# A change to a kernel

A Trainium2 kernel in raw Bass. Each change is traced through the code before it is run; then its result is given, and at the end why.

## The inputs

From the reference program:

~~~python
kernel_name = 'mk_perceiver_d1_seqx_r2_6fbb17'
~~~

The reference program's inputs, by name, type and shape:

~~~text
x: float32 [4, 128, 512]
ctx_1024: float32 [4, 2048, 512]
L0_xattn_w_proj: float32 [512, 512]
L0_xattn_b_proj: float32 [512]
L0_attn_norm_w: float32 [512]
L0_attn_W_in: float32 [512, 192]
L0_attn_b_in: float32 [192]
L0_attn_W_x: float32 [64, 64]
L0_attn_b_x: float32 [64]
L0_attn_W_dt: float32 [64, 64]
L0_attn_b_dt: float32 [64]
L0_attn_W_out: float32 [64, 512]
L0_attn_b_out: float32 [512]
L0_ffn_gate_w: float32 [8, 512]
L0_ffn_gate_bias: float32 [8]
L0_ffn_w1: float32 [8, 512, 512]
L0_ffn_w3: float32 [8, 512, 512]
L0_ffn_w2: float32 [8, 512, 512]
L0_ffn_sw1: float32 [1024, 512]
L0_ffn_sw3: float32 [1024, 512]
L0_ffn_sw2: float32 [512, 1024]
~~~

## The kernel

This version passes the check below. Parts that the changes do not touch are left out, as marked.

~~~python
import concourse.bass as bass
from concourse import mybir
import numpy as np
F32 = mybir.dt.float32
I32 = mybir.dt.int32
F16 = mybir.dt.float16
U32 = mybir.dt.uint32
ALU = mybir.AluOpType
ACT = mybir.ActivationFunctionType
AX = mybir.AxisListType
P = 128
B = 4
D = 512
C = D // P
S = 2048
J = S // P
HD = 32
HG = P // HD
G = B * C
T = B * P
ST = 64
E = 8
K_TOP = 2
HS = J // 2
MB = HG * HG
KS = 3 * HD
KM = KS + 2
SC = float(HD) ** -0.5
EPS = 1e-5
WS = 16.0
NB = K_TOP * T // P + E - 1
NV = NB - E
ROWS = 1
STAGES = ([("shared", 0, it) for it in range(C)] + [("shared", 1, 0)] + [("block", k, 0) for k in range(NB)]
          + [("shared", 1, it) for it in range(1, C)])
FRONT = C + 1
STAGE_OF = {(kind, a, it): n for n, (kind, a, it) in enumerate(STAGES)}
def stage_of_block(k):
    return STAGE_OF["block", k, 0]
def seq_of_block(k):
    return 1 if k == 0 else k + 2
def seq_of_stage(n):
    kind, a, _ = STAGES[n]
    return seq_of_block(a) if kind == "block" else 2 * a
def home_of(q):
    return {0: 0, 1: 1, 2: 2}.get(q, (q - 1) % 2)
def splits_at(n):
    kind, k, it = STAGES[n]
    if kind == "shared":
        return {1: [(1, 0)], 2: [(1, 1), (2, 0)], 3: [(2, 1), (1, 2), (2, 2)], 4: [(3, 0)]}.get(n, [])
    return ([(seq_of_block(k + 1), m) for m in (1, 2) if k < NB - 1]
            + [(seq_of_block(k + 2), 0) for _ in range(1) if k + 2 < NB])
def build_program(nc, t, out):
    sb = nc.alloc_sbuf_tensor
    scoped = []
    def temp(name, shape, dt):
        h = nc.sbuf_tensor(name, shape, dt)
        scoped.append(h)
        return h.__enter__()
# ... lines 60 to 64 left out
    yg = big
    xr = wproj.bitcast(F16)
    wide = wproj.bitcast(F16).rearrange("p n (a z c) -> p n a z c", a=HG, z=2)
    zw, q0 = wide[:, 0:2, :, :, :], wide[:, 2:4, :, :, :]
    win = sb("win", [P, C, 4 * ST], F32)
    normw = sb("normw", [P, C], F32)
    biases = sb("biases", [P, 2, D], F32)
# ... lines 72 to 75 left out
    eps = sb("eps", [P, 2], F32)
# ... lines 77 to 81 left out
    one = sb("one", [P, P], F32)
    trih = sb("trih", [P, 2, P], F16)
    idf = sb("idf", [P, P], F32)
    idh = sb("idh", [P, P], F16)
# ... lines 86 to 94 left out
    r1 = sb("r1", [P, 3, B], F32)
# ... lines 96 to 105 left out
    kt = temp("kt", [P, 2, HG, S // 4], F32)
    kh = temp("kh", [P, 2, HG, S // 4], F16)
    kl = temp("kl", [P, 2, HG, S // 4], F16)
    kstk = temp("kstk", [KM, 2, HG, HG, S // 4], F16)
    third = wst[0:KM, 1, :, :, :].rearrange("p m c n -> p (m c n)").bitcast(F16)[:, 0:HG * S]
    stacks = [kstk[:, 0, :, :, :], kstk[:, 1, :, :, :],
              third.rearrange("p (q a s) -> p q a s", q=HG, a=HG)]
    v = temp("v", [P, 2, J, P], F32)
    pt = temp("pt", [P, 4, 2, HG, P], F32)
# ... lines 115 to 117 left out
    q2 = temp("q2", [KM, 2, HG, P], F16)
# ... lines 119 to 121 left out
    ones = temp("ones", [P, HD], F32)
# ... lines 123 to 152 left out
    xs_rows = nc.dram_tensor("xs_rows", (NB * P, 2 * D), F16, kind="Internal").ap()
    ys_rows = nc.dram_tensor("ys_rows", (NB * P, D), F32, kind="Internal").ap()
    xg, ye = x[:, 0:3, :].bitcast(F16), xn[:, 0:2, :]
    sil = win[:, :, :].rearrange("p (h c) n -> p h (c n)", h=2)
    bank = nc.alloc_psum_tensor("bank", [P, 8, 512], F32)
    def half_bank(n):
        return bank[:, n, :].bitcast(F16)
    sem = nc.alloc_semaphore
    consts = sem("consts_loaded")
    x_in = sem("x_loaded")
    x0_in = sem("x_first_batch_loaded")
    id_in = sem("identity_loaded")
    ones_in = sem("ones_rows_loaded")
    kt_in = [sem("kt_loaded_0"), sem("kt_loaded_1")]
    v_in = [sem("v_loaded_0"), sem("v_loaded_1")]
    k_rep = [[sem(f"k_stacked_{q}_{h}") for h in range(2)] for q in range(3)]
    split_hi = sem("split_hi")
    split_lo = sem("split_lo")
    lo_dve = sem("split_lo_by_vector")
    ones_set = sem("ones_set")
# ... lines 173 to 180 left out
    xs_lo = sem("queries_low")
    wide_hi = sem("wide_queries_high")
    wide_lo = sem("wide_queries_low")
    wq_ready = sem("wide_queries_transposed")
    wq_done = sem("wide_queries_copied")
    qT_ready = sem("queries_transposed")
    q1_done = sem("queries_copied")
    sh_ready = sem("shifted_transposed")
    q2_done = sem("shifted_copied")
    m_ready = sem("max_ring_filled")
    m_taken = sem("max_ring_taken")
    mx_step = sem("max_step")
    st_done = sem("scores_ready")
    exp_done = sem("exp_done")
# ... lines 195 to 229 left out
    one_set = sem("constants_set")
# ... lines 231 to 261 left out
    MAXIMA = (range(4, 8), range(8, 12), range(12, MB), range(0, 4))
    def block_of(k):
        h, k = divmod(k, 2 * HG)
        return k // 2, 2 * h + k % 2
    def queries_of(j):
        q = xn[:, :, :].rearrange("p b (c n) -> p (b c) n", c=C)[:, j, :].rearrange("p (a d) -> p a d", a=HG)
        return q, xs[:, j % 2, :, :]
    def maxima_in(i, p):
        j = i + 1 + p // 3
        return [(j, k) for k in MAXIMA[p] if j < G]
    def scores_in(i, p):
        return [n for n in (HS * i + 2 * p + 2, HS * i + 2 * p + 3) if n < HS * G]
    CONSTS = [(bproj[:, :], "bproj"), (bout[:, :], "bout"), (wproj[:, :, :], "wproj"), (win[:, :, :], "win"),
# ... lines 275 to 278 left out
    def stack_rows(eng, j, h, src, rows):
        for row in rows:
            for q in (2 * h, 2 * h + 1):
                eng.dma_start(stacks[j % 3][row:row + HD, q, :, :],
                              src[q * HD:(q + 1) * HD, j % 2, :, :]).then_inc(k_rep[j % 3][h], 16)
    @blk.sync
    def _(sp):
        def load_k(j):
            if j >= 2:
                sp.wait_ge(lo_dve, 2 if j < 4 else 3)
                if j > 2:
                    sp.wait_ge(split_lo, j - 2)
            sp.dma_start(kt[:, j % 2, :, :], t["keysT"][j]).then_inc(kt_in[j % 2], 16)
        def load_v(j):
            if j >= 2:
                sp.wait_ge(pv_done, HS * (j - 1))
            sp.dma_start(v[:, j % 2, :, :], t["vals"][j]).then_inc(v_in[j % 2], 16)
        def copies(j, h, src, rows):
            stack_rows(sp, j, h, src, rows)
        def stack(j, h):
            sp.wait_ge(split_hi, 2 * j + 2)
            if j >= 3:
                sp.wait_ge(st_done, HS * (j - 3) + HS // 2 * (h + 1))
            copies(j, h, kh, (0, 2 * HD))
            if j > 0:
                sp.wait_ge(split_lo, j)
            if j in (0, 2):
                sp.wait_ge(lo_dve, 2 if j == 0 else 3)
            copies(j, h, kl, (HD,))
        sp.dma_start(x[:, 0, :], t["x"][:, 0, :]).then_inc(x0_in, 16)
        load_k(0)
        sp.dma_start(idh[:, :], t["idh"]).then_inc(id_in, 16)
        load_k(1)
        sp.dma_start(kstk[KS:KM, :, :, :, :].rearrange("k b q a s -> k (b q a s)"),
                     t["ones"].rearrange("k b a s -> k (b a s)")).then_inc(ones_in, 16)
        sp.dma_start(third[KS:KM, :], t["ones"][:, 0, :, :].rearrange("k a s -> k (a s)")).then_inc(ones_in, 16)
        stack(0, 0)
        stack(0, 1)
        load_k(2)
        stack(1, 0)
        load_v(0)
        stack(1, 1)
        load_k(3)
        sp.dma_start(x[:, 1:B, :], t["x"][:, 1:B, :]).then_inc(x_in, 16)
        stack(2, 0)
        load_v(1)
        stack(2, 1)
        load_v(2)
        stack(3, 0)
        load_k(4)
        stack(3, 1)
        for i in range(G):
            if 0 < i < G - 4:
                load_k(i + 4)
            if 1 < i < G - 1:
                load_v(i + 1)
            if i == G - 4:
                for dst, name in CONSTS:
                    sp.dma_start(dst, t[name]).then_inc(consts, 16)
            if i in (G - 3, G - 2):
                for m in ((0,), (1, 2))[i - G + 3]:
                    sp.dma_start(wst[:, 0, m, :, :], t["ffw"][0, m]).then_inc(w_in[0][m], 16)
            if 0 < i < G - 3:
                stack(i + 3, 0)
# ... lines 343 to 349 left out
        def load_w(q, m, expert):
            sp.wait_ge(w_lo[m], q - 1)
            sp.dma_start(wst[:, q % 2, m, :, :], t["ffw"][expert, m]).then_inc(w_in[q % 2][m], 16)
# ... lines 353 to 362 left out
        def expert_of(k):
            return 2 + k if k < E else over[k - E] + 2
# ... lines 365 to 369 left out
        for b in range(B):
            sp.wait_ge(x3_done, b + 1)
            sp.dma_start(out[b], x1[:, b, :]).then_inc(stored, 16)
        sp.wait_ge(stored, 16 * B)
    NC = 16 * len(CONSTS)
    @blk.scalar
    def _(act):
        def split_keys(j, h):
            heads = slice(h * HG // 2, (h + 1) * HG // 2)
            if h == 0:
                act.wait_ge(kt_in[j % 2], 16 * (j // 2 + 1))
                if j >= 2:
                    for half in range(2):
                        act.wait_ge(k_rep[(j - 2) % 3][half], 16 * 6 * ((j - 2) // 3 + 1))
                    if j - 2 < ROWS:
                        act.wait_ge(m_ready, MB * (j - 1))
            act.activation(kh[:, j % 2, heads, :].rearrange("p a s -> p (a s)"),
                           kt[:, j % 2, heads, :].rearrange("p a s -> p (a s)"), ACT.Copy).then_inc(split_hi, 1)
        def root(ready, count, b0, b1):
            act.wait_ge(ready, count)
            act.activation(lnv[:, 0, b0:b1], mv[:, b0:b1, 1], ACT.Sqrt, bias=eps[:, 0:1]).then_inc(roots, 1)
        def wide_high(j):
            q, _ = queries_of(j)
            act.wait_ge(xn_done, 1)
            if j >= 2:
                act.wait_ge(wq_ready, j - 1)
            act.activation(zw[:, j % 2, :, 0, :].rearrange("p a (r d) -> p a r d", r=HG),
                           q.unsqueeze(2).broadcast_to([P, HG, HG, HD]), ACT.Copy).then_inc(wide_hi, 1)
        def take_wide(j):
            if j >= 2:
                act.wait_ge(m_ready, MB * (j - 1))
            act.wait_ge(wq_ready, j + 1)
            for half in range(2):
                act.activation(q0[:, j % 2, 2 * half:2 * half + 2, :, :].rearrange("k a z t -> k (a z t)"),
                               half_bank(6 + (j + 1) % 2)[:, 512 * half:512 * half + 512], ACT.Copy).then_inc(wq_done, 1)
        def take_queries(j):
            if j < ROWS:
                take_wide(j)
                return
            act.wait_ge(qT_ready, j - ROWS + 1)
            if j >= 2:
                act.wait_ge(m_ready, MB * (j - 1))
            act.activation(q1[:, j % 2, :, :], half_bank(6 + (j + 1) % 2)[0:KS, 512:1024]
                           .rearrange("k (a t) -> k a t", a=HG), ACT.Copy).then_inc(q1_done, 1)
        def take_shifted(j):
            act.wait_ge(sh_ready, j + 1)
            if j >= 2:
                act.wait_ge(st_done, HS * (j - 1))
            act.activation(q2[:, j % 2, :, :], half_bank(6 + j % 2)[0:KM, 512:1024]
                           .rearrange("k (a t) -> k a t", a=HG), ACT.Copy).then_inc(q2_done, 1)
        def queries_high(j):
            q, z = queries_of(j)
            act.wait_ge(xn_done, j // C + 1)
            if j >= 2:
                act.wait_ge(sh_ready, j - 1)
            act.activation(z[:, :, 0:2 * HD].rearrange("p a (r d) -> p a r d", r=2),
                           q.unsqueeze(2).broadcast_to([P, HG, 2, HD]), ACT.Copy).then_inc(xs_hi, 1)
        def exponent(n):
            act.wait_ge(st_done, n + 1)
            if n >= 4:
                act.wait_ge(pv_done, n - 3)
                act.wait_ge(add_done, n - 3)
            act.activation(pt[:, n % 4, :, :, :].rearrange("p j a t -> p (j a t)"),
                           bank[:, 2 * (n % 2):2 * (n % 2) + 2, :].rearrange("p j n -> p (j n)"),
                           ACT.Exp, scale=SC).then_inc(exp_done, 1)
        act.wait_ge(eps_set, 2)
        act.activation(r1[:, 0, 0:2], eps[:, :], ACT.Sqrt)
        root(ln1_var, 1, 0, 1)
        wide_high(0)
        for h in range(2):
            split_keys(0, h)
        take_queries(0)
        queries_high(0)
        queries_high(1)
        for h in range(2):
            split_keys(1, h)
        take_queries(1)
        act.activation(r1[:, 1, 0:2], eps[:, :], ACT.Exp)
        take_shifted(0)
        for n in range(2):
            exponent(n)
            split_keys(2, n)
        queries_high(2)
        def split_first(m):
            act.wait_ge(w_in[0][m], 16)
            if m == 0:
                act.wait_ge(split_lo, G - 1)
                for j in (G - 2, G - 1):
                    for half in range(2):
                        act.wait_ge(k_rep[j % 3][half], 16 * 6 * (j // 3 + 1))
            act.activation(ws[:, 0, 0, m, :, :].rearrange("p c n -> p (c n)"),
                           wst[:, 0, m, :, :].rearrange("p c n -> p (c n)"), ACT.Copy, scale=WS).then_inc(w_hi[m], 1)
        for i in range(G):
            for p in range(HS // 2):
# ... lines 464 to 466 left out
                    split_first(0)
                if p == 1 and i + 2 < G:
                    take_queries(i + 2)
                if p in ((2, 3) if i < 3 else (0, 1)) and i + 3 < G:
                    split_keys(i + 3, p % 2)
                if p == 2 and i + 1 < G:
                    take_shifted(i + 1)
# ... lines 474 to 479 left out
        def split_high(q, m):
            act.wait_ge(w_in[q % 2][m], 16 * (q // 2 + 1))
            if q >= 3:
                before = C - 1 if q == 3 else stage_of_block(q - 4)
                act.wait_ge((a_ready, b_ready, down_done)[m], before + 1)
            act.activation(ws[:, home_of(q), 0, m, :, :].rearrange("p c n -> p (c n)"),
                           wst[:, q % 2, m, :, :].rearrange("p c n -> p (c n)"), ACT.Copy, scale=WS)\
                .then_inc(w_hi[m], 1)
        def copy_high(b):
            act.wait_ge(h3T_ready, b + 1)
            act.activation(xh[:, :, b * P:(b + 1) * P], bank[:, b, :].rearrange("p (c n) -> p c n", c=C),
                           ACT.Copy).then_inc(xh_done, 1)
        def copy_normed(b):
            act.wait_ge(hnT_ready, b + 1)
            act.activation(hnT[:, :, b * P:(b + 1) * P], bank[:, 4 + b, :].rearrange("p (c n) -> p c n", c=C),
                           ACT.Copy).then_inc(hnT_act, 1)
# ... lines 496 to 526 left out
        def silu(n):
            act.wait_ge(a_ready, n + 1)
            if n >= 2:
                act.wait_ge(mul_done, n - 1)
            act.activation(sil[:, n % 2, :], bank[:, 6 if n == 1 else 4, :], ACT.Silu, scale=1.0 / WS)\
                .then_inc(sil_done, 1)
        def hidden_high(n):
            act.wait_ge(mul_done, n + 1)
            if n >= 2:
                act.wait_ge(down_done, n - 1)
            act.activation(hh[:, n % 2, :], hf[:, n % 2, :], ACT.Copy).then_inc(h_hi, 1)
        def copy_out(k):
            act.wait_ge(down_done, stage_of_block(k) + 1)
            if k >= 2:
                act.wait_ge(y_st[k % 2], 16 * (k // 2))
            act.activation(ye[:, k % 2, :], bank[:, 7, :], ACT.Copy, scale=1.0 / WS).then_inc(ye_done, 1)
# ... lines 543 to 553 left out
    def _(pool):
        def split_keys(j, a):
            if a % 2 == 0:
                pool.wait_ge(split_hi, 2 * j + a // 2 + 1)
            low = pool.tensor_tensor(kl[:, j % 2, a, :], kt[:, j % 2, a, :], kh[:, j % 2, a, :], ALU.subtract)
            if a == HG - 1:
                low.then_inc(split_lo, 1)
        pool.memset(eps[:, 0:1], EPS).then_inc(eps_set, 1)
        pool.memset(eps[:, 1:2], EPS * 1e-8).then_inc(eps_set, 1)
        pool.memset(ones[:, :], 1.0).then_inc(ones_set, 1)
        pool.memset(one[:, :], 1.0).then_inc(one_set, 1)
        pool.memset(trih[:, 1, :], 1.0).then_inc(one_set, 1)
        def queries_low(j):
            q, z = queries_of(j)
            pool.wait_ge(xs_hi, j + 1)
            pool.tensor_tensor(z[:, :, 2 * HD:KS], q, z[:, :, 0:HD], ALU.subtract).then_inc(xs_lo, 1)
        queries_low(0)
        queries_low(1)
        for a in range(HG):
            split_keys(1, a)
        queries_low(2)
        def pair_sum(n):
            pool.wait_ge(exp_done, n + 1)
            if n >= 4:
                pool.wait_ge(den_done, n - 3)
            pool.tensor_tensor(ps2[:, n % 4, :, :], pt[:, n % 4, 0, :, :], pt[:, n % 4, 1, :, :], ALU.add)\
                .then_inc(add_done, 1)
        def add_bias(b):
            pool.wait_ge(xn_done, B)
            pool.wait_ge(consts, NC)
            pool.tensor_tensor(x[:, b, :], x[:, b, :], bproj[:, :], ALU.add).then_inc(xb_done, 1)
        for i in range(G - 1):
            for hs in range(HS):
                pair_sum(HS * i + hs)
                if i == 0 and hs == 1:
                    for a in (2, 3):
                        split_keys(2, a)
                late = 2 * (i < 3)
                if hs in (3 + late, 5 + late) and i + 3 < G:
                    for a in ((0, 1) if hs == 3 + late else (2, 3)):
                        split_keys(i + 3, a)
# ... lines 595 to 608 left out
        def load_x(k):
            if k >= 3:
                pool.wait_ge(xt_ready, k - 2)
            pool.dma_start(xg[:, k % 3, :], xs_rows[k * P:(k + 1) * P, :]).then_inc(xg_in[k % 3], 16)
        def store_y(k):
            pool.wait_ge(ye_done, k + 1)
            pool.dma_start(ys_rows[k * P:(k + 1) * P, :], ye[:, k % 2, :]).then_inc(y_st[k % 2], 16)
# ... lines 616 to 638 left out
    def _(dve):
        links = [0]
        def link(ins):
            links[0] += 1
            ins.then_inc(chain, 1)
            dve.wait_ge(chain, links[0])
        def stats(src, b, done):
            link(dve.bn_stats(st6[:, b, :], src[:, b, :]))
            dve.bn_aggr(mv[:, b, :], st6[:, b, :]).then_inc(done, 1)
        def take_max(j, k):
            a, q = block_of(k)
            dve.wait_ge(m_ready, MB * j + k + 1)
            dve.tensor_reduce(mx[:, a, q:q + 1], bank[:, 4 + k % 2, :], AX.X, ALU.max).then_inc(m_taken, 1)
        def shift(j):
            dve.wait_ge(m_taken, MB * (j + 1))
            z = xs[:, j % 2, :, :]
            dve.tensor_reduce(z[:, :, KS:KS + 1], mx[:, :, :], AX.X, ALU.max, negate=True).then_inc(mx_step, 1)
            dve.tensor_reduce(negm[:, :, 0:1], mx[:, :, :], AX.X, ALU.max, negate=True).then_inc(mx_step, 1)
            dve.wait_ge(mx_step, 4 * j + 1)
            dve.tensor_reduce(negm[:, :, 1:2], z[:, :, KS:KS + 1], AX.X, ALU.max, negate=True).then_inc(mx_step, 1)
            dve.wait_ge(mx_step, 4 * j + 3)
            with nc.allow_low_precision(reason="the sum of two terms is exact and rounded once"):
                dve.tensor_reduce(z[:, :, KS + 1:KM], negm[:, :, :], AX.X, ALU.add).then_inc(mx_step, 1)
        def invert(i):
            dve.wait_ge(den_done, HS * (i + 1))
            if i > 0:
                dve.wait_ge(o_free, i)
            dve.reciprocal(rden[:, :], bank[:, 6 + i % 2, P:2 * P]).then_inc(o_rd, 1)
        def divide(i):
            dve.wait_ge(o_rd, i + 1)
            dve.tensor_tensor(ao[:, i, :], bank[:, 6 + i % 2, 0:P], rden[:, :], ALU.mult).then_inc(o_free, 1)
        def first_norm(b0, b1):
            for b in range(b0, b1):
                stats(x, b, ln1_var)
        def first_normed(b):
            dve.tensor_scalar(xn[:, b, :], x[:, b, :], mv[:, b, 0:1], lnv[:, 2, b:b + 1], ALU.subtract,
                              ALU.mult).then_inc(xn_done, 1)
        dve.wait_ge(x0_in, 16)
        first_norm(0, 1)
        def low_parts(j, h):
            dve.wait_ge(split_hi, 2 * j + h + 1)
            heads = slice(2 * h, 2 * h + 2)
            dve.tensor_tensor(kl[:, j % 2, heads, :], kt[:, j % 2, heads, :], kh[:, j % 2, heads, :], ALU.subtract)\
                .then_inc(lo_dve, 1)
        dve.wait_ge(roots, 1)
        link(dve.reciprocal(lnv[:, 2, 0:1], lnv[:, 0, 0:1]))
        first_normed(0)
        dve.wait_ge(xn_done, 1)
        dve.wait_ge(wide_hi, 1)
        dve.tensor_tensor(zw[:, 0, :, 1, :].rearrange("p a (r d) -> p a r d", r=HG),
                          queries_of(0)[0].unsqueeze(2).broadcast_to([P, HG, HG, HD]),
                          zw[:, 0, :, 0, :].rearrange("p a (r d) -> p a r d", r=HG), ALU.subtract).then_inc(wide_lo, 1)
        low_parts(0, 0)
        low_parts(0, 1)
        for k in range(0, MB, 2):
            a, q = block_of(k)
            dve.wait_ge(m_ready, k + 2)
            pair = 2 * (k // 2 % 3)
            dve.tensor_reduce(mx[:, a, q:q + 2], bank[:, pair:pair + 2, :], AX.X, ALU.max).then_inc(m_taken, 2)
        shift(0)
        for j, k in maxima_in(-1, 3):
            take_max(j, k)
        def scale_win():
            dve.wait_ge(consts, NC)
            for c in range(C):
                dve.tensor_scalar(win[:, c, :], win[:, c, :], normw[:, c:c + 1], None, ALU.mult)\
                    .then_inc(win_done, 1)
        def split_low(q, m):
            dve.wait_ge(w_hi[m], q + 1)
            dve.scalar_tensor_tensor(ws[:, home_of(q), 1, m, :, :].rearrange("p c n -> p (c n)"),
                                     wst[:, q % 2, m, :, :].rearrange("p c n -> p (c n)"), WS,
                                     ws[:, home_of(q), 0, m, :, :].rearrange("p c n -> p (c n)"),
                                     ALU.mult, ALU.subtract).then_inc(w_lo[m], 1)
        def make_constants():
            dve.wait_ge(one_set, 2)
            dve.tensor_scalar(starts[:, :], iota[:, :], float(P), None, ALU.mult)
            link(dve.tensor_tensor_scan(upper[:, :], one[:, :], idf[:, :], 0.0, ALU.mult, ALU.add))
            dve.tensor_tensor(trih[:, 0, :], upper[:, :], idf[:, :], ALU.subtract).then_inc(tri_done, 1)
            link(dve.tensor_copy(gwh[:, :, 0:E], gwt[:, :, :]))
            dve.tensor_tensor(gwh[:, :, E:2 * E], gwt[:, :, :], gwh[:, :, 0:E], ALU.subtract).then_inc(gw_split, 1)
        def pair_sum(n):
            dve.wait_ge(add_done, n)
            dve.wait_ge(exp_done, n + 1)
            dve.wait_ge(den_done, n - 3)
            dve.tensor_tensor(ps2[:, n % 4, :, :], pt[:, n % 4, 0, :, :], pt[:, n % 4, 1, :, :], ALU.add)\
                .then_inc(add_done, 1)
        for i in range(G):
            for p in range(HS // 2):
# ... lines 727 to 746 left out
                    scale_win()
                if i == G - 1 and p == 1:
                    make_constants()
                if p == 0 and i == 0:
                    low_parts(2, 0)
        invert(G - 1)
        divide(G - 1)
        split_low(0, 0)
# ... lines 755 to 787 left out
        def third_norm(b):
            dve.wait_ge(roots, 11 + b)
            link(dve.reciprocal(lnv[:, 2, b:b + 1], lnv[:, 0, b:b + 1]))
            dve.tensor_scalar(xn[:, b, :], x2[:, b, :], mv[:, b, 0:1], lnv[:, 2, b:b + 1], ALU.subtract,
                              ALU.mult).then_inc(h3_done, 1)
        def split_tokens(b):
            dve.wait_ge(xh_done, b + 1)
            dve.tensor_tensor(xl[:, :, b * P:(b + 1) * P], bank[:, b, :].rearrange("p (c n) -> p c n", c=C),
                              xh[:, :, b * P:(b + 1) * P], ALU.subtract).then_inc(xl_done, 1)
# ... lines 797 to 812 left out
        def over_e(col):
            return r1[:, col, :].unsqueeze(2).broadcast_to([P, B, E])
# ... lines 815 to 835 left out
            def per_token(row):
                return row.unsqueeze(1).broadcast_to([P, B, E])
# ... lines 838 to 864 left out
        def gated(n):
            dve.wait_ge(sil_done, n + 1)
            dve.wait_ge(b_ready, n + 1)
            dve.scalar_tensor_tensor(hf[:, n % 2, :], bank[:, 7 if n == 1 else 5, :], 1.0 / WS, sil[:, n % 2, :],
                                     ALU.mult, ALU.mult).then_inc(mul_done, 1)
        def hidden_low(n):
            dve.wait_ge(h_hi, n + 1)
            dve.tensor_tensor(hl[:, n % 2, :], hf[:, n % 2, :], hh[:, n % 2, :], ALU.subtract).then_inc(h_lo, 1)
        def slots(k):
            dve.wait_ge(xt_ready, k + 1)
            if k >= 2:
                dve.wait_ge(b_ready, stage_of_block(k - 2) + 1)
            dve.tensor_copy(xt[:, k % 2, :, :], half_bank(6).rearrange("p (c n) -> p c n", c=2 * C)).then_inc(xt_done, 1)
        choose_experts()
        def combine(b):
            dve.wait_ge(yg_in[b], 16 * K_TOP)
            link(dve.scalar_tensor_tensor(x2[:, b, :], yg[:, K_TOP * b, :], gk[:, 0, b:b + 1], x2[:, b, :], ALU.mult,
                                          ALU.add))
            link(dve.scalar_tensor_tensor(x2[:, b, :], yg[:, K_TOP * b + 1, :], gk[:, 1, b:b + 1], x2[:, b, :],
                                          ALU.mult, ALU.add))
        def finish(b):
            dve.wait_ge(y_ready, b + 1)
            dve.scalar_tensor_tensor(x1[:, b, :], bank[:, b, :], 1.0 / WS, x2[:, b, :], ALU.mult, ALU.add)\
                .then_inc(x3_done, 1)
# ... lines 889 to 915 left out
        finish(B - 1)
    @blk.tensor
    def _(pe):
        def wide_queries(j):
            pe.wait_ge(wide_lo, j + 1)
            for n in range(2 * HG):
                mm = pe.transpose(half_bank(6 + (j + 1) % 2)[:, n * P:(n + 1) * P], zw[:, j % 2, n // 2, n % 2, :],
                                  idh[:, :])
            mm.then_inc(wq_ready, 1)
        def queries(j):
            if j < ROWS:
                wide_queries(j)
                return
            pe.wait_ge(xs_lo, j + 1)
            if j >= 3:
                pe.wait_ge(o_free, j - 2)
            for a in range(HG):
                mm = pe.transpose(half_bank(6 + (j + 1) % 2)[0:KS, 512 + a * P:512 + (a + 1) * P],
                                  xs[:, j % 2, a, 0:KS], idh[:, :])
            mm.then_inc(qT_ready, 1)
        def max_scores(j, k):
            a, q = block_of(k)
            if k == 0:
                pe.wait_ge(q1_done, j - ROWS + 1)
            if k % (2 * HG) == 0:
                pe.wait_ge(k_rep[j % 3][k // (2 * HG)], 16 * 6 * (j // 3 + 1))
            pe.wait_ge(m_taken, MB * j + k - 1)
            pe.matmul(bank[:, 4 + k % 2, :], q1[:, j % 2, a, :], stacks[j % 3][0:KS, q, a, :],
                      start=True, stop=True).then_inc(m_ready, 1)
        def max_pair(j, k):
            a, q = block_of(k)
            pe.wait_ge(wq_done, 2 * j + a // 2 + 1)
            pe.wait_ge(split_hi, 2 * j + a // 2 + 1)
            if k >= 6:
                pe.wait_ge(m_taken, k - 4)
            home = k % 6
            for n, (z, keys) in enumerate(((0, kh), (1, kh), (0, kl))):
                if n == 2:
                    pe.wait_ge(lo_dve, a // 2 + 1)
                for d in range(2):
                    lanes = slice((q + d) * HD, (q + d + 1) * HD)
                    mm = pe.matmul(bank[:, home + d, :], q0[lanes, j % 2, a, z, :], keys[lanes, j % 2, a, :],
                                   start=(n == 0), stop=(n == 2))
                    if n == 2:
                        mm.then_inc(m_ready, 1)
        def shifted(j):
            pe.wait_ge(mx_step, 4 * j + 4)
            if j < ROWS:
                pe.wait_ge(xs_lo, j + 1)
            following = min(j + 1, G - 1)
            if following < ROWS:
                pe.wait_ge(wq_done, 2 * following + 2)
            else:
                pe.wait_ge(q1_done, following - ROWS + 1)
            for a in range(HG):
                mm = pe.transpose(half_bank(6 + j % 2)[0:KM, 512 + a * P:512 + (a + 1) * P], xs[:, j % 2, a, :],
                                  idh[:, :])
            mm.then_inc(sh_ready, 1)
        def scores(n):
            i, hs = divmod(n, HS)
            if hs == 0:
                pe.wait_ge(q2_done, i + 1)
            if i < ROWS and hs % (HS // 2) == 0:
                pe.wait_ge(k_rep[i % 3][hs // (HS // 2)], 16 * 6 * (i // 3 + 1))
            if n >= 2:
                pe.wait_ge(exp_done, n - 1)
            for j in range(2):
                tile = 2 * hs + j
                for a in range(HG):
                    mm = pe.matmul(bank[:, 2 * (n % 2) + j, a * P:(a + 1) * P],
                                   stacks[i % 3][:, tile // 4, a, tile % 4 * P:(tile % 4 + 1) * P], q2[:, i % 2, a, :],
                                   start=True, stop=True)
            mm.then_inc(st_done, 1)
        def values(n):
            i, hs = divmod(n, HS)
            pe.wait_ge(exp_done, n + 1)
            if hs == 0:
                pe.wait_ge(v_in[i % 2], 16 * (i // 2 + 1))
                if i >= 2:
                    pe.wait_ge(o_free, i - 1)
            for j in range(2):
                tile = 2 * hs + j
                for a in range(HG):
                    mm = pe.matmul(bank[a * HD:(a + 1) * HD, 6 + i % 2, 0:P], v[:, i % 2, tile, a * HD:(a + 1) * HD],
                                   pt[:, n % 4, j, a, :], start=(tile == 0), stop=(tile == J - 1),
                                   skip_group_check=True)
            mm.then_inc(pv_done, 1)
        def denominators(n):
            i, hs = divmod(n, HS)
            pe.wait_ge(add_done, n + 1)
            for a in range(HG):
                mm = pe.matmul(bank[a * HD:(a + 1) * HD, 6 + i % 2, P:2 * P], ones[:, :], ps2[:, n % 4, a, :],
                               start=False, stop=(hs == HS - 1), skip_group_check=True)
            mm.then_inc(den_done, 1)
        pe.wait_ge(ones_set, 1)
        pe.wait_ge(id_in, 16)
        def keep_busy(count):
            for _ in range(count):
                pe.matmul(bank[:, 7, 0:P], one[:, :], one[:, :], start=True, stop=True)
        pe.wait_ge(one_set, 1)
        keep_busy(20)
        queries(0)
        for k in range(0, MB, 2):
            max_pair(0, k)
        queries(1)
        keep_busy(6)
        shifted(0)
        def first_products(i, p):
            tenants = maxima_in(i, p)
            for a, n in enumerate(scores_in(i, p)):
                for j, k in tenants[a:a + 1]:
                    max_scores(j, k)
                if p == 1 and a == 1 and i + 2 < G:
                    queries(i + 2)
                scores(n)
            for j, k in tenants[2:]:
                max_scores(j, k)
        def second_products(i, p):
            done = [HS * i + 2 * p, HS * i + 2 * p + 1]
            for n in (done[0] - 2, done[1] - 2):
                if n >= 0:
                    denominators(n)
            for n in done:
                values(n)
# ... lines 1040 to 1062 left out
        def project(b):
            pe.wait_ge(o_free, C * (b + 1))
            for c in range(C):
                mm = pe.matmul(bank[:, b, :], ao[:, C * b + c, :], wproj[:, c, :], start=(c == 0), stop=(c == C - 1))
            mm.then_inc(proj_done, 1)
        def transpose_normed(b):
            pe.wait_ge(hn_done, b + 1)
            for c in range(C):
                mm = pe.transpose(bank[:, 4 + b, c * P:(c + 1) * P], hn[:, b, c * P:(c + 1) * P], idf[:, :])
            mm.then_inc(hnT_ready, 1)
        def scan_in(b0, b1, n, columns, ready):
            pe.wait_ge(hnT_act, b1)
            part = slice(b0 * P, b1 * P)
            for c in range(C):
                mm = pe.matmul(bank[:, n, part], win[:, c, columns], hnT[:, c, part], start=(c == 0),
                               stop=(c == C - 1))
            mm.then_inc(ready, 1)
        UZ, GG = slice(0, 2 * ST), slice(2 * ST, 4 * ST)
# ... lines 1081 to 1133 left out
        def transpose_slots(k):
            pe.wait_ge(xg_in[k % 3], 16 * (k // 3 + 1))
            pe.wait_ge(xt_done, k) if k else pe.wait_ge(mul_done, 2)
            for c in range(2 * C):
                mm = pe.transpose(half_bank(6)[:, c * P:(c + 1) * P], xg[:, k % 3, c * P:(c + 1) * P], idh[:, :])
            mm.then_inc(xt_ready, 1)
        def transpose_tokens(b):
            pe.wait_ge(h3_done, b + 1)
            for c in range(C):
                mm = pe.transpose(bank[:, b, c * P:(c + 1) * P], xn[:, b, c * P:(c + 1) * P], idf[:, :])
            mm.then_inc(h3T_ready, 1)
        FIRST, SECOND = slice(0, T // 2), slice(T // 2, T)
# ... lines 1146 to 1228 left out
def kernel(**inputs):
# ... lines 1230 to 1233 left out
    def rows(w):
        w = w.reshape(*w.shape[:-2], w.shape[-2] // P, P, w.shape[-1])
        return np.moveaxis(w, -2, -3)
    def spread(row):
        return np.broadcast_to(row, (P, *row.shape))
# ... lines 1239 to 1244 left out
    for n, part in enumerate((a["attn_b_in"][P:], a["attn_b_x"], a["attn_b_dt"])):
# ... lines 1246 to 1270 left out
    for name, arr in arrays.items():
        arr = np.ascontiguousarray(arr)
        feed[f"in_{name}"] = arr
        aps[name] = nc.dram_tensor(f"in_{name}", arr.shape, mybir.dt.from_np(arr.dtype), kind="ExternalInput").ap()
    out = nc.dram_tensor("out_0", (B, P, D), F32, kind="ExternalOutput").ap()
# ... lines 1276 to 1279 left out
~~~

## The check

Each version is built for the chip and then run in the instruction-level simulator with its race detector on. The run must end, and the outputs must be finite and agree with the reference within bounds. A version can fail by a data race, a semaphore race, a deadlock, NaN or inf, wrong values, a read of memory that it has not written, or a refusal by the build. The simulator fills memory that was never written with NaN and refuses most reads of bytes that still belong to an earlier tile.

## Change 1, to the kernel above

~~~diff
--- before.py
+++ after.py
@@ -30,7 +30,6 @@
 WS = 16.0
 NB = K_TOP * T // P + E - 1
 NV = NB - E
-ROWS = 1
 STAGES = ([("shared", 0, it) for it in range(C)] + [("shared", 1, 0)] + [("block", k, 0) for k in range(NB)]
           + [("shared", 1, it) for it in range(1, C)])
 FRONT = C + 1
@@ -65,7 +64,7 @@
     yg = big
     xr = wproj.bitcast(F16)
     wide = wproj.bitcast(F16).rearrange("p n (a z c) -> p n a z c", a=HG, z=2)
-    zw, q0 = wide[:, 0:2, :, :, :], wide[:, 2:4, :, :, :]
+    zw, q0 = wide[:, 0, :, :, :], wide[:, 1, :, :, :]
     win = sb("win", [P, C, 4 * ST], F32)
     normw = sb("normw", [P, C], F32)
     biases = sb("biases", [P, 2, D], F32)
@@ -106,9 +105,10 @@
     kt = temp("kt", [P, 2, HG, S // 4], F32)
     kh = temp("kh", [P, 2, HG, S // 4], F16)
     kl = temp("kl", [P, 2, HG, S // 4], F16)
-    kstk = temp("kstk", [KM, 2, HG, HG, S // 4], F16)
+    kstk = temp("kstk", [P, 2, HG, HG, S // 4], F16)
     third = wst[0:KM, 1, :, :, :].rearrange("p m c n -> p (m c n)").bitcast(F16)[:, 0:HG * S]
-    stacks = [kstk[:, 0, :, :, :], kstk[:, 1, :, :, :],
+    kh0, kl0 = kstk[:, 0, 0, :, :], kstk[:, 0, 1, :, :]
+    stacks = [kstk[0:KM, 0, :, :, :], kstk[0:KM, 1, :, :, :],
               third.rearrange("p (q a s) -> p q a s", q=HG, a=HG)]
     v = temp("v", [P, 2, J, P], F32)
     pt = temp("pt", [P, 4, 2, HG, P], F32)
@@ -266,6 +266,10 @@
     def queries_of(j):
         q = xn[:, :, :].rearrange("p b (c n) -> p (b c) n", c=C)[:, j, :].rearrange("p (a d) -> p a d", a=HG)
         return q, xs[:, j % 2, :, :]
+    def copied(j):
+        return 16 * 6 * (j // 3 + (j % 3 > 0))
+    def tile_of(i, hs, j):
+        return 2 * hs + j if i else C * (2 * (hs % 2) + j) + hs // 2
     def maxima_in(i, p):
         j = i + 1 + p // 3
         return [(j, k) for k in MAXIMA[p] if j < G]
@@ -285,9 +289,7 @@
     def _(sp):
         def load_k(j):
             if j >= 2:
-                sp.wait_ge(lo_dve, 2 if j < 4 else 3)
-                if j > 2:
-                    sp.wait_ge(split_lo, j - 2)
+                sp.wait_ge(split_lo, j - 2) if j > 2 else sp.wait_ge(lo_dve, 2)
             sp.dma_start(kt[:, j % 2, :, :], t["keysT"][j]).then_inc(kt_in[j % 2], 16)
         def load_v(j):
             if j >= 2:
@@ -298,35 +300,32 @@
         def stack(j, h):
             sp.wait_ge(split_hi, 2 * j + 2)
             if j >= 3:
-                sp.wait_ge(st_done, HS * (j - 3) + HS // 2 * (h + 1))
+                sp.wait_ge(st_done, HS * (j - 3) + HS // 2 * (h + 1 if j > 3 else 2))
             copies(j, h, kh, (0, 2 * HD))
-            if j > 0:
-                sp.wait_ge(split_lo, j)
-            if j in (0, 2):
-                sp.wait_ge(lo_dve, 2 if j == 0 else 3)
+            sp.wait_ge(split_lo, j)
             copies(j, h, kl, (HD,))
         sp.dma_start(x[:, 0, :], t["x"][:, 0, :]).then_inc(x0_in, 16)
         load_k(0)
         sp.dma_start(idh[:, :], t["idh"]).then_inc(id_in, 16)
+        def ones_rows(stack):
+            sp.dma_start(stack, t["ones"][:, 0, :, :].rearrange("k a s -> k (a s)")).then_inc(ones_in, 16)
         load_k(1)
-        sp.dma_start(kstk[KS:KM, :, :, :, :].rearrange("k b q a s -> k (b q a s)"),
-                     t["ones"].rearrange("k b a s -> k (b a s)")).then_inc(ones_in, 16)
-        sp.dma_start(third[KS:KM, :], t["ones"][:, 0, :, :].rearrange("k a s -> k (a s)")).then_inc(ones_in, 16)
-        stack(0, 0)
-        stack(0, 1)
+        ones_rows(stacks[1][KS:KM, :, :, :].rearrange("k q a s -> k (q a s)"))
+        ones_rows(third[KS:KM, :])
         load_k(2)
         stack(1, 0)
         load_v(0)
         stack(1, 1)
         load_k(3)
-        sp.dma_start(x[:, 1:B, :], t["x"][:, 1:B, :]).then_inc(x_in, 16)
         stack(2, 0)
         load_v(1)
         stack(2, 1)
+        sp.dma_start(x[:, 1:B, :], t["x"][:, 1:B, :]).then_inc(x_in, 16)
+        load_k(4)
         load_v(2)
         stack(3, 0)
-        load_k(4)
         stack(3, 1)
+        ones_rows(stacks[0][KS:KM, :, :, :].rearrange("k q a s -> k (q a s)"))
         for i in range(G):
             if 0 < i < G - 4:
                 load_k(i + 4)
@@ -378,35 +377,26 @@
             heads = slice(h * HG // 2, (h + 1) * HG // 2)
             if h == 0:
                 act.wait_ge(kt_in[j % 2], 16 * (j // 2 + 1))
-                if j >= 2:
+                if j >= 3:
                     for half in range(2):
-                        act.wait_ge(k_rep[(j - 2) % 3][half], 16 * 6 * ((j - 2) // 3 + 1))
-                    if j - 2 < ROWS:
-                        act.wait_ge(m_ready, MB * (j - 1))
-            act.activation(kh[:, j % 2, heads, :].rearrange("p a s -> p (a s)"),
+                        act.wait_ge(k_rep[(j - 2) % 3][half], copied(j - 2))
+            keys = kh[:, j % 2, heads, :] if j else kh0[:, heads, :]
+            act.activation(keys.rearrange("p a s -> p (a s)"),
                            kt[:, j % 2, heads, :].rearrange("p a s -> p (a s)"), ACT.Copy).then_inc(split_hi, 1)
         def root(ready, count, b0, b1):
             act.wait_ge(ready, count)
             act.activation(lnv[:, 0, b0:b1], mv[:, b0:b1, 1], ACT.Sqrt, bias=eps[:, 0:1]).then_inc(roots, 1)
-        def wide_high(j):
-            q, _ = queries_of(j)
+        def wide_high():
             act.wait_ge(xn_done, 1)
-            if j >= 2:
-                act.wait_ge(wq_ready, j - 1)
-            act.activation(zw[:, j % 2, :, 0, :].rearrange("p a (r d) -> p a r d", r=HG),
-                           q.unsqueeze(2).broadcast_to([P, HG, HG, HD]), ACT.Copy).then_inc(wide_hi, 1)
-        def take_wide(j):
-            if j >= 2:
-                act.wait_ge(m_ready, MB * (j - 1))
-            act.wait_ge(wq_ready, j + 1)
+            act.activation(zw[:, :, 0, :].rearrange("p a (r d) -> p a r d", r=HG),
+                           queries_of(0)[0].unsqueeze(2).broadcast_to([P, HG, HG, HD]), ACT.Copy).then_inc(wide_hi, 1)
+        def take_wide():
+            act.wait_ge(wq_ready, 1)
             for half in range(2):
-                act.activation(q0[:, j % 2, 2 * half:2 * half + 2, :, :].rearrange("k a z t -> k (a z t)"),
-                               half_bank(6 + (j + 1) % 2)[:, 512 * half:512 * half + 512], ACT.Copy).then_inc(wq_done, 1)
+                act.activation(q0[:, 2 * half:2 * half + 2, :, :].rearrange("k a z t -> k (a z t)"),
+                               half_bank(7)[:, 512 * half:512 * half + 512], ACT.Copy).then_inc(wq_done, 1)
         def take_queries(j):
-            if j < ROWS:
-                take_wide(j)
-                return
-            act.wait_ge(qT_ready, j - ROWS + 1)
+            act.wait_ge(qT_ready, j)
             if j >= 2:
                 act.wait_ge(m_ready, MB * (j - 1))
             act.activation(q1[:, j % 2, :, :], half_bank(6 + (j + 1) % 2)[0:KS, 512:1024]
@@ -435,20 +425,21 @@
         act.wait_ge(eps_set, 2)
         act.activation(r1[:, 0, 0:2], eps[:, :], ACT.Sqrt)
         root(ln1_var, 1, 0, 1)
-        wide_high(0)
+        wide_high()
         for h in range(2):
             split_keys(0, h)
-        take_queries(0)
+        take_wide()
         queries_high(0)
         queries_high(1)
         for h in range(2):
             split_keys(1, h)
+        for h in range(2):
+            split_keys(2, h)
+        act.activation(r1[:, 1, 0:2], eps[:, :], ACT.Exp)
         take_queries(1)
-        act.activation(r1[:, 1, 0:2], eps[:, :], ACT.Exp)
         take_shifted(0)
-        for n in range(2):
-            exponent(n)
-            split_keys(2, n)
+        exponent(0)
+        exponent(1)
         queries_high(2)
         def split_first(m):
             act.wait_ge(w_in[0][m], 16)
@@ -456,7 +447,7 @@
                 act.wait_ge(split_lo, G - 1)
                 for j in (G - 2, G - 1):
                     for half in range(2):
-                        act.wait_ge(k_rep[j % 3][half], 16 * 6 * (j // 3 + 1))
+                        act.wait_ge(k_rep[j % 3][half], copied(j))
             act.activation(ws[:, 0, 0, m, :, :].rearrange("p c n -> p (c n)"),
                            wst[:, 0, m, :, :].rearrange("p c n -> p (c n)"), ACT.Copy, scale=WS).then_inc(w_hi[m], 1)
         for i in range(G):
@@ -467,7 +458,7 @@
                     split_first(0)
                 if p == 1 and i + 2 < G:
                     take_queries(i + 2)
-                if p in ((2, 3) if i < 3 else (0, 1)) and i + 3 < G:
+                if p in ((2, 3) if i < 2 else (0, 1)) and i + 3 < G:
                     split_keys(i + 3, p % 2)
                 if p == 2 and i + 1 < G:
                     take_shifted(i + 1)
@@ -569,8 +560,9 @@
             pool.tensor_tensor(z[:, :, 2 * HD:KS], q, z[:, :, 0:HD], ALU.subtract).then_inc(xs_lo, 1)
         queries_low(0)
         queries_low(1)
-        for a in range(HG):
-            split_keys(1, a)
+        for j in (1, 2):
+            for a in range(HG):
+                split_keys(j, a)
         queries_low(2)
         def pair_sum(n):
             pool.wait_ge(exp_done, n + 1)
@@ -585,10 +577,7 @@
         for i in range(G - 1):
             for hs in range(HS):
                 pair_sum(HS * i + hs)
-                if i == 0 and hs == 1:
-                    for a in (2, 3):
-                        split_keys(2, a)
-                late = 2 * (i < 3)
+                late = 2 * (i < 2)
                 if hs in (3 + late, 5 + late) and i + 3 < G:
                     for a in ((0, 1) if hs == 3 + late else (2, 3)):
                         split_keys(i + 3, a)
@@ -675,21 +664,18 @@
                               ALU.mult).then_inc(xn_done, 1)
         dve.wait_ge(x0_in, 16)
         first_norm(0, 1)
-        def low_parts(j, h):
-            dve.wait_ge(split_hi, 2 * j + h + 1)
-            heads = slice(2 * h, 2 * h + 2)
-            dve.tensor_tensor(kl[:, j % 2, heads, :], kt[:, j % 2, heads, :], kh[:, j % 2, heads, :], ALU.subtract)\
-                .then_inc(lo_dve, 1)
         dve.wait_ge(roots, 1)
         link(dve.reciprocal(lnv[:, 2, 0:1], lnv[:, 0, 0:1]))
         first_normed(0)
         dve.wait_ge(xn_done, 1)
         dve.wait_ge(wide_hi, 1)
-        dve.tensor_tensor(zw[:, 0, :, 1, :].rearrange("p a (r d) -> p a r d", r=HG),
+        dve.tensor_tensor(zw[:, :, 1, :].rearrange("p a (r d) -> p a r d", r=HG),
                           queries_of(0)[0].unsqueeze(2).broadcast_to([P, HG, HG, HD]),
-                          zw[:, 0, :, 0, :].rearrange("p a (r d) -> p a r d", r=HG), ALU.subtract).then_inc(wide_lo, 1)
-        low_parts(0, 0)
-        low_parts(0, 1)
+                          zw[:, :, 0, :].rearrange("p a (r d) -> p a r d", r=HG), ALU.subtract).then_inc(wide_lo, 1)
+        for h in range(2):
+            heads = slice(2 * h, 2 * h + 2)
+            dve.wait_ge(split_hi, h + 1)
+            dve.tensor_tensor(kl0[:, heads, :], kt[:, 0, heads, :], kh0[:, heads, :], ALU.subtract).then_inc(lo_dve, 1)
         for k in range(0, MB, 2):
             a, q = block_of(k)
             dve.wait_ge(m_ready, k + 2)
@@ -747,8 +733,6 @@
                     scale_win()
                 if i == G - 1 and p == 1:
                     make_constants()
-                if p == 0 and i == 0:
-                    low_parts(2, 0)
         invert(G - 1)
         divide(G - 1)
         split_low(0, 0)
@@ -916,16 +900,7 @@
         finish(B - 1)
     @blk.tensor
     def _(pe):
-        def wide_queries(j):
-            pe.wait_ge(wide_lo, j + 1)
-            for n in range(2 * HG):
-                mm = pe.transpose(half_bank(6 + (j + 1) % 2)[:, n * P:(n + 1) * P], zw[:, j % 2, n // 2, n % 2, :],
-                                  idh[:, :])
-            mm.then_inc(wq_ready, 1)
         def queries(j):
-            if j < ROWS:
-                wide_queries(j)
-                return
             pe.wait_ge(xs_lo, j + 1)
             if j >= 3:
                 pe.wait_ge(o_free, j - 2)
@@ -936,47 +911,67 @@
         def max_scores(j, k):
             a, q = block_of(k)
             if k == 0:
-                pe.wait_ge(q1_done, j - ROWS + 1)
+                pe.wait_ge(q1_done, j)
             if k % (2 * HG) == 0:
-                pe.wait_ge(k_rep[j % 3][k // (2 * HG)], 16 * 6 * (j // 3 + 1))
+                pe.wait_ge(k_rep[j % 3][k // (2 * HG)], copied(j))
             pe.wait_ge(m_taken, MB * j + k - 1)
             pe.matmul(bank[:, 4 + k % 2, :], q1[:, j % 2, a, :], stacks[j % 3][0:KS, q, a, :],
                       start=True, stop=True).then_inc(m_ready, 1)
-        def max_pair(j, k):
+        def wide_queries():
+            pe.wait_ge(wide_lo, 1)
+            for n in range(2 * HG):
+                mm = pe.transpose(half_bank(7)[:, n * P:(n + 1) * P], zw[:, n // 2, n % 2, :], idh[:, :])
+            mm.then_inc(wq_ready, 1)
+        def first_maxima(k):
             a, q = block_of(k)
-            pe.wait_ge(wq_done, 2 * j + a // 2 + 1)
-            pe.wait_ge(split_hi, 2 * j + a // 2 + 1)
+            pe.wait_ge(wq_done, a // 2 + 1)
+            pe.wait_ge(split_hi, a // 2 + 1)
             if k >= 6:
                 pe.wait_ge(m_taken, k - 4)
-            home = k % 6
-            for n, (z, keys) in enumerate(((0, kh), (1, kh), (0, kl))):
+            for n, (z, keys) in enumerate(((0, kh0), (1, kh0), (0, kl0))):
                 if n == 2:
                     pe.wait_ge(lo_dve, a // 2 + 1)
                 for d in range(2):
                     lanes = slice((q + d) * HD, (q + d + 1) * HD)
-                    mm = pe.matmul(bank[:, home + d, :], q0[lanes, j % 2, a, z, :], keys[lanes, j % 2, a, :],
+                    mm = pe.matmul(bank[:, k % 6 + d, :], q0[lanes, a, z, :], keys[lanes, a, :],
                                    start=(n == 0), stop=(n == 2))
                     if n == 2:
                         mm.then_inc(m_ready, 1)
+        def first_scores(n):
+            if n == 0:
+                pe.wait_ge(q2_done, 1)
+            if n >= 2:
+                pe.wait_ge(exp_done, n - 1)
+            part = slice(n // 2 * P, (n // 2 + 1) * P)
+            for a in range(HG):
+                for m, (z, keys) in enumerate(((0, kh0), (0, kl0), (1, kh0))):
+                    for j in range(2):
+                        q = 2 * (n % 2) + j
+                        lanes = slice(q * HD, (q + 1) * HD)
+                        pe.matmul(bank[:, 2 * (n % 2) + j, a * P:(a + 1) * P], keys[lanes, a, part],
+                                  q0[lanes, a, z, :], start=(m == 0), stop=False)
+                for j in range(2):
+                    mm = pe.matmul(bank[:, 2 * (n % 2) + j, a * P:(a + 1) * P], stacks[1][KS:KM, 0, 0, 0:P],
+                                   q2[KS:KM, 0, a, :], start=False, stop=True)
+            mm.then_inc(st_done, 1)
         def shifted(j):
             pe.wait_ge(mx_step, 4 * j + 4)
-            if j < ROWS:
-                pe.wait_ge(xs_lo, j + 1)
-            following = min(j + 1, G - 1)
-            if following < ROWS:
-                pe.wait_ge(wq_done, 2 * following + 2)
-            else:
-                pe.wait_ge(q1_done, following - ROWS + 1)
+            if j == 0:
+                pe.wait_ge(xs_lo, 1)
+            pe.wait_ge(q1_done, min(j + 1, G - 1))
             for a in range(HG):
                 mm = pe.transpose(half_bank(6 + j % 2)[0:KM, 512 + a * P:512 + (a + 1) * P], xs[:, j % 2, a, :],
                                   idh[:, :])
             mm.then_inc(sh_ready, 1)
         def scores(n):
             i, hs = divmod(n, HS)
+            if i == 0:
+                first_scores(n)
+                return
             if hs == 0:
                 pe.wait_ge(q2_done, i + 1)
-            if i < ROWS and hs % (HS // 2) == 0:
-                pe.wait_ge(k_rep[i % 3][hs // (HS // 2)], 16 * 6 * (i // 3 + 1))
+            if n == 3 * HS:
+                pe.wait_ge(ones_in, 48)
             if n >= 2:
                 pe.wait_ge(exp_done, n - 1)
             for j in range(2):
@@ -994,7 +989,7 @@
                 if i >= 2:
                     pe.wait_ge(o_free, i - 1)
             for j in range(2):
-                tile = 2 * hs + j
+                tile = tile_of(i, hs, j)
                 for a in range(HG):
                     mm = pe.matmul(bank[a * HD:(a + 1) * HD, 6 + i % 2, 0:P], v[:, i % 2, tile, a * HD:(a + 1) * HD],
                                    pt[:, n % 4, j, a, :], start=(tile == 0), stop=(tile == J - 1),
@@ -1007,16 +1002,16 @@
                 mm = pe.matmul(bank[a * HD:(a + 1) * HD, 6 + i % 2, P:2 * P], ones[:, :], ps2[:, n % 4, a, :],
                                start=False, stop=(hs == HS - 1), skip_group_check=True)
             mm.then_inc(den_done, 1)
-        pe.wait_ge(ones_set, 1)
-        pe.wait_ge(id_in, 16)
         def keep_busy(count):
             for _ in range(count):
                 pe.matmul(bank[:, 7, 0:P], one[:, :], one[:, :], start=True, stop=True)
         pe.wait_ge(one_set, 1)
         keep_busy(20)
-        queries(0)
+        pe.wait_ge(ones_set, 1)
+        pe.wait_ge(id_in, 16)
+        wide_queries()
         for k in range(0, MB, 2):
-            max_pair(0, k)
+            first_maxima(k)
         queries(1)
         keep_busy(6)
         shifted(0)
~~~

### Trace

1. Hunks, in order.
- `ROWS` removed; `zw, q0` become `wide[:, 0]`, `wide[:, 1]` (alias of `wproj`).
- `kstk` grows from KM=98 to 128 partitions with the same bytes per partition; new `kh0`, `kl0` alias `kstk[:, 0, 0]` and `kstk[:, 0, 1]`, inside `stacks[0]`.
- `copied(j)` gives new `k_rep` thresholds; `tile_of` gives a new value-tile order for i=0.
- SP: `load_k` and `stack` waits change, `stack(0, ·)` is gone, the ones rows go in three DMAs on `ones_in`, `load_k(4)` moves earlier.
- ACT: `split_keys(0)` writes `kh0`, `split_keys(2)` moves earlier, the late rule becomes `i < 2`.
- Pool: all four heads of `split_keys(2)`. DVE: writes `kl0`; `low_parts(2, 0)` is removed.
- PE: new `first_scores` (banks 0 to 3), `ones_in >= 48` at n=24, `keep_busy` moves ahead of `ones_set` and `id_in`.

2. Constants: HS=8, G=16, HG=4, J=16, MB=16, KS=96, S//4=512.

3. Do the `k_rep` counts match? One `stack(j, h)` issues 3 rows × 2 q = 6 DMAs, adding 96. Slot 1 is filled at j=1,4,…: `copied(1)`=96, `copied(4)`=192. Slot 2: `copied(2)`=96, `copied(14)`=96·5 for j=2,5,8,11,14. Slot 0 now starts at j=3: `copied(3)`=96, `copied(15)`=96·5 for j=3,6,9,12,15. Every threshold equals its producer count.

4. Are `kh` and `kl` reused too early? `split_keys(2)` writes `kh[:, 0]` with no `k_rep` wait; j=0 now uses `kh0`, so slot 0 is untouched until then. j=3 waits on `k_rep[1]` at `copied(1)`, which covers both the `kh` and `kl` copies of j=1. Pool's write of `kl` follows through `split_hi`. `load_k(2)` waits `lo_dve >= 2`, after DVE's reads of `kt[:, 0]`, which follow ACT's. `load_k(4)` waits `split_lo >= 2`: Pool increments once for j=1 and once for j=2, and j=2 is now wholly Pool's. These close.

5. When is `kh0`/`kl0` overwritten? `stack(3, h)` waits `st_done >= 8` for both h, so all eight `first_scores` are complete. The third `ones_rows` writes partitions 96, 97 of slot 0, which overlap `kh0` lanes 96 to 127; SP issues it after `stack(3, 1)`, behind the same wait. Its reader `scores(24)` waits `ones_in >= 48`.

6. Who orders the read `stacks[1][KS:KM, 0, 0, 0:P]` in `first_scores(0)`? The writer is the first `ones_rows` DMA on `ones_in`. The only printed wait on `ones_in` is at n=24. The old cover was `k_rep[0]`, from DMAs queued later on SP, and that wait is removed. `max_scores(1, k)` waits `k_rep[1][0]` only at k=0 and `[1]` at k=8; the PE prologue after `shifted(0)` lies in left-out lines 1040 to 1062, and DVE's `maxima_in(-1, 3)` yields j=1, k=0..3, so `max_scores(1, 0)` runs in that prologue at an unseen place. The Trainium skill, "DMA: Bandwidth & Descriptors", says HWDGE completion is not FIFO per issuing engine, only that a semaphore write lands after earlier writes of the same SDMA engine. A 32-partition copy uses 16 engines, which include those of the 2-partition ones DMA. A possible race, dependent on unseen order.

7. Value tile order for i=0. `first_scores(n)` with lanes q=2(n%2)+j and `part` n//2 computes key tile (q, n//2), which in the stacked indexing is tile 4q + n//2. `tile_of(0, hs, j)` = 4(2(hs%2)+j) + hs//2 agrees. Tile 0 comes at hs=0, j=0 (first, `start`); tile 15 at hs=7, j=1 (last). Matches.

8. The products: hi·hi, lo(keys)·hi, hi·lo(query), then ones × shift rows. `q2[KS:KM, 0, a, :]` holds the two shift rows, written by `take_shifted(0)`, awaited by `q2_done >= 1`. The stack rows are (kh, kl, kh) against (hi, hi, lo), the same sum. `q0` is awaited earlier through `wq_done` in `first_maxima`. Operands start at partition 96 for both sides, a legal row tile.

9. Written-bits. For each a, m=0 has `start=True` and clears the whole bank on all four quadrants (M=128). Head a finishes all four matmuls per bank before head a+1 starts, so cleared bits only touch finished columns, and data stays. Within a, the later matmuls add onto bits set by m=0. Correct if ordered.

10. Row tiles into one bank. Run n=0, a=0: m-loop issues bank 0 from lanes 0:32 (row tile 0) and bank 1 from lanes 32:64 (row tile 32), three times each. Then the closing pair writes bank 0 and bank 1, columns 0:128, from partitions 96:98, row tile 96. So bank 0 receives row tile 0 then row tile 96 back to back, with only one matmul to bank 1 between; bank 1 receives row tile 32 directly followed, one instruction later, by row tile 96. Then a=1 returns to row tile 0 on bank 0 with `start=True`, right after the tile-96 writes. No semaphore wait stands anywhere inside the a-loop. The Trainium skill, "PSUM — Partial Sum Buffer", states that different row tiles cannot access one bank at the same time, that software must synchronise them, and that two such writes of one tiling mode into one bank × quadrant raise the collision error. "TensorE: Matmul & The Clock Gate" states that matmuls on different row groups run concurrently, starting a few ns apart. All outputs span 128 partitions, so the quadrants coincide. The conflict is in the instruction stream on every schedule. For odd n, bank 3 takes q=3 (tile 96) throughout and is clean, but bank 2 takes tile 64 and then tile 96, the same fault.

11. Contrast with `first_maxima`: bank k%6+d takes one row tile per group, and reuse after k≥6 waits `m_taken >= k-4`. For k=6, `m_taken >= 2` covers banks 0, 1 from k=0. Its last use of banks 0 to 3 precedes `first_scores(0)` through `m_taken`, `shift(0)`, `mx_step`, `sh_ready` and `q2_done`. That part closes.

12. Deadlock in the prologue? ACT's `split_keys(2, 0)` needs `kt_in[0] >= 32`; `load_k(2)` needs `lo_dve >= 2`, which needs `wide_hi` and `split_hi` 1, 2, all earlier on ACT. `take_queries(1)` needs `qT_ready >= 1` from `queries(1)`, needing `xs_lo >= 2`, earlier on Pool. SP's `x[:, 1:B]` load now follows `stack(2, 1)`, which needs `split_hi >= 6` and `split_lo >= 2`. `split_keys(5)` moves to i=2, p=0 and needs `load_k(5)` (SP loop i=1, after `st_done >= 8` and `split_lo >= 3`) and `copied(3)`; both reachable during i=0 and i=1. `keep_busy` reads only `one`, covered by `one_set >= 1`. No cycle in the printed lines.

13. Weighing. Counts, aliases, tile order and accumulation flags close. Two suspicions stay at `first_scores(0)`: the ones rows read with no `ones_in` wait (possible, partly left out) and the unsynchronised writes from row tile 96 into banks just written from row tiles 0 and 32 (present on every schedule). Both are data races, the second a PSUM bank conflict, met before any value error. The forecast is a data race in `first_scores`.

Verdict before the run: it fails with a data race (chance of passing: 22 in 100).

### Result

The version failed with a data race.

~~~text
PsumBankConflict: PSUM bank conflict (core 0): PE WRITE(bank) and the earlier PE WRITE(bank) both use PSUM bank 0, partitions 0-31, and nothing orders them: the earlier instruction is PE instruction #95 and engine PE is only synchronized with PE instructions through #90. PSUM collision: two Tensor Engine matmuls from different row tiles (stationary operands at SBUF partitions 0 and 96, tiling mode 32x128) write the same PSUM bank quadrant (partitions 0-127 and 0-127) without ordering. The PE array runs different row tiles of one tiling mode concurrently; on trn2 this is NRT error 1004 (PSUM_COLLISION) at 4 or more fp32 columns per matmul and silently wrong sums at 1-2 columns.
Prior Instruction I-3810 :  PE Matmult out=[dt.float32@bank_set:[[4096, 128], [1, 128]]] in=[dt.float16@ao_wproj_set+5248:[[8192, 32], [1, 128]], dt.float16@kstk_set:[[16384, 32], [1, 128]]] start_tensor_calc=False stop_tensor_calc=False tile_size=(32, 128) tile_position=(0, 0) 
Current Instruction I-3812 :  PE Matmult out=[dt.float32@bank_set:[[4096, 128], [1, 128]]] in=[dt.float16@q2_set+98304:[[1024, 2], [1, 128]], dt.float16@kstk_set+1581056:[[16384, 2], [1, 128]]] start_tensor_calc=False stop_tensor_calc=True tile_size=(32, 128) tile_position=(96, 0) 
~~~

## Trying a fix

Step 10 found it: in `first_scores(0)` the `q2[KS:KM, 0, a, :]` matmul (tile 96, I-3812) follows I-3810 (tile 0) into bank 0, with PE synchronized only through #90. Here a completion wait is to separate the products in each bank from the row tile 96 matmuls; step 6's `ones_in` gap gets a wait too.

~~~diff
--- before.py
+++ after.py
@@ -192,4 +192,5 @@
     mx_step = sem("max_step")
     st_done = sem("scores_ready")
+    st_parts = sem("score_products_done")
     exp_done = sem("exp_done")
     add_done = sem("pair_sums_ready")
@@ -941,4 +942,5 @@
             if n == 0:
                 pe.wait_ge(q2_done, 1)
+                pe.wait_ge(ones_in, 32)
             if n >= 2:
                 pe.wait_ge(exp_done, n - 1)
@@ -949,9 +951,13 @@
                         q = 2 * (n % 2) + j
                         lanes = slice(q * HD, (q + 1) * HD)
-                        pe.matmul(bank[:, 2 * (n % 2) + j, a * P:(a + 1) * P], keys[lanes, a, part],
-                                  q0[lanes, a, z, :], start=(m == 0), stop=False)
+                        mm = pe.matmul(bank[:, 2 * (n % 2) + j, a * P:(a + 1) * P], keys[lanes, a, part],
+                                       q0[lanes, a, z, :], start=(a == 0 and m == 0), stop=False,
+                                       skip_group_check=True)
+            mm.then_inc(st_parts, 1)
+            pe.wait_ge(st_parts, n + 1)
+            for a in range(HG):
                 for j in range(2):
                     mm = pe.matmul(bank[:, 2 * (n % 2) + j, a * P:(a + 1) * P], stacks[1][KS:KM, 0, 0, 0:P],
-                                   q2[KS:KM, 0, a, :], start=False, stop=True)
+                                   q2[KS:KM, 0, a, :], start=False, stop=True, skip_group_check=True)
             mm.then_inc(st_done, 1)
         def shifted(j):
~~~

Each bank takes one row tile for all heads, then a wait for those products, then tile 96; `exp_done` orders the next tenant. Only the first product per bank clears the written-bits, so later heads overwrite clear columns and the shift rows add. `st_parts` rises once per call. The two early ones loads reach 32. The risks are one more semaphore, the skipped group bookkeeping that `values` already uses, and a hidden fault in left-out lines. Chance of passing: 80 in 100.

The patched version passed the check.

The run confirms that the version passes with the regrouped products and the `st_parts` wait; it was not run on a chip. That cures the conflict and keeps the change. "step 6's `ones_in` gap" guessed at left-out lines, where a wait may stand; the added wait was not tested alone.

## Why change 1 failed

Matmuls from different row tiles of one tiling mode must not write one bank × quadrant without synchronisation, and queue order on PE does not give it. The rule is in the message and in the Trainium skill, "PSUM — Partial Sum Buffer". With 128 columns per matmul, a chip would raise error 1004 (not run on a chip).

Before the change, `scores` multiplied all `KM` rows, shift rows included, in one matmul from partition 0, so `scores` wrote each score bank from one row tile.

The trace in hindsight. Step 10 decided it. One phrase there is false: bank 1's tile 32 write "directly followed, one instruction later" by tile 96. The tile 96 write comes two instructions later, after the closing matmul to bank 0. Step 1's "inside `stacks[0]`" holds only for partitions 0 to 97: `kh0` and `kl0` also use partitions 98 to 127 of that slot of `kstk`. Nothing in the failure turns on it.

Step 6 rested on left-out lines for the place of `max_scores(1, 0)`. Its claim that `k_rep[0]` was the old cover of the ones rows is not shown: the printed lines of the original hold no wait on `ones_in`, and one may stand in the left-out PE lines. Counting the printed PE prologue gives 20+8+48+4+6+4 = 90 instructions. The message has PE synchronized through #90 and the earlier write at #95, which fits the fifth matmul of `first_scores(0)`, so it is likely that no `max_scores` ran before `first_scores(0)`. The first run stopped at the bank conflict, and the patched version waits for `ones_in` in `first_scores(0)`, so neither run settles whether the ones read was a race. Step 12's "reachable" also leaned on left-out loop lines.

To carry over. When matmuls on partition slices write one PSUM bank, list the start partition of every matmul's operands per bank × quadrant, across accumulation groups as well as within one. Where the row tile changes within one tiling mode, as with extra rows at partition 96 or on the return to the first tile, the later write needs a wait for the earlier one to complete or an explicit drain. Otherwise the writes can come from one row tile, for example after a copy of the rows, or go to different banks or quadrants.
